# A change to a kernel

A Trainium2 kernel in raw Bass. Each change is traced through the code before it is run; then its result is given, and at the end why.

## The inputs

The reference program's inputs, by name, type and shape:

~~~text
L0_attn_x: float32 [4, 1024, 128]
L0_attn_Wq: float32 [2, 128, 128]
L0_attn_Wk: float32 [128, 128]
L0_attn_Wv: float32 [128, 128]
L0_attn_Wo: float32 [128, 256]
L0_ffn_wg1: float32 [128, 32]
L0_ffn_bg1: float32 [32]
L0_ffn_wg2: float32 [32, 40]
L0_ffn_bg2: float32 [40]
L0_ffn_We: float32 [20, 128, 128]
L0_ffn_be: float32 [20, 128]
L1_attn_W_in: float32 [384, 128]
L1_attn_W_out: float32 [128, 128]
L1_attn_ln_g: float32 [128]
L1_attn_ln_b: float32 [128]
L1_ffn_w1: float32 [4, 128, 512]
L1_ffn_b1: float32 [4, 512]
L1_ffn_w2: float32 [4, 512, 128]
L1_ffn_b2: float32 [4, 128]
L1_ffn_wr: float32 [128, 4]
L1_ffn_br: float32 [4]
L2_attn_q_w: float32 [128, 128]
L2_attn_q_b: float32 [128]
L2_attn_k_w: float32 [128, 128]
L2_attn_k_b: float32 [128]
L2_attn_v_w: float32 [128, 128]
L2_attn_v_b: float32 [128]
L2_attn_out_w: float32 [128, 128]
L2_attn_out_b: float32 [128]
L2_attn_rel_emb: float32 [32, 16]
L2_attn_grep_w: float32 [8, 8]
L2_attn_grep_b: float32 [8]
L2_attn_grep_a: float32 [16]
L2_ffn_w_q: float32 [2048, 128]
L2_ffn_keys: float32 [8, 32, 2, 128]
L2_ffn_expert_down: float32 [1024, 128]
L2_ffn_expert_up: float32 [1024, 128]
L2_ffn_norm_w: float32 [128]
L3_attn_A: float32 [64, 64]
L3_attn_Bm: float32 [128, 64]
L3_attn_W_imp: float32 [128, 64]
L3_attn_W_router: float32 [64, 128]
L3_attn_compress: float32 [64, 128, 128]
L3_attn_K: float32 [4096, 128]
L3_attn_V: float32 [4096, 128]
L3_ffn_gate_w: float32 [8, 128]
L3_ffn_expert_bias: float32 [8]
L3_ffn_w_up: float32 [8, 176, 128]
L3_ffn_w_down: float32 [8, 128, 176]
L3_ffn_shared_w_up: float32 [176, 128]
L3_ffn_shared_w_down: float32 [128, 176]
~~~

## The kernel

This version passes the check below. Parts that the changes do not touch are left out, as marked.

~~~python
from contextlib import ExitStack
import concourse.bass as bass
from concourse import mybir
import numpy as np
F32 = mybir.dt.float32
BF16 = mybir.dt.bfloat16
U32 = mybir.dt.uint32
ALU = mybir.AluOpType
ACT = mybir.ActivationFunctionType
AX = mybir.AxisListType
P = 128
B = 4
T = 1024
TILES = T // P
# ... lines 15 to 18 left out
class Event:
    def __init__(self, room, name, per, unit=1, ahead=False):
        self.sem, self.per, self.unit, self.ahead = room.sem(name), per, unit, int(ahead)
        if ahead:
            room.nc.gpsimd.sem_inc(self.sem, unit)
    def by(self, instruction):
        return instruction.then_inc(self.sem, self.unit)
    def wait(self, eng, it, k, first=0):
        if isinstance(it, int) and it * self.per + k <= 0:
            return
        assert isinstance(it, int) or first * self.per + k + self.ahead > 0, self.sem
        eng.wait_ge(self.sem, (it * self.per + k + self.ahead) * self.unit)
class Ring:
    def __init__(self, room, name, banks, per, ahead=False):
        self.banks, self.per = banks, per
        self.full = Event(room, name + "_full", per, ahead=ahead)
        self.free = Event(room, name + "_free", per, ahead=True)
        self.claimed = self.taken = 0
# ... lines 37 to 43 left out
    def take(self, eng, it):
        n = self.taken
        self.taken += 1
        self.full.wait(eng, it, n + 1)
# ... lines 48 to 50 left out
    def settle(self, eng, it):
        self.free.wait(eng, it, self.taken)
# ... lines 53 to 64 left out
class Steps:
    def __init__(self, eng, sem):
        self.eng, self.sem, self.n = eng, sem, 0
# ... lines 68 to 70 left out
    def settle(self):
        if self.n:
            self.eng.wait_ge(self.sem, self.n)
# ... lines 74 to 76 left out
    def restart(self):
        self.settle()
        if self.n:
            self.eng.sem_clear(self.sem)
        self.n = 0
def bare(eng, passed):
    eng.sem_inc(passed, 1)
class Room:
    def __init__(self, ctx, nc, stage):
        self.ctx, self.nc, self.stage, self.sems = ctx, nc, stage, []
        ctx.callback(self.release)
    def release(self):
        self.nc.clear_and_free_semaphores(self.sems)
    def begin(self):
        self.nc.all_engine_barrier()
        return self.ctx.enter_context(self.nc.Block())
    def sb(self, name, shape, dtype=F32):
        return self.ctx.enter_context(self.nc.sbuf_tensor(f"{self.stage}_{name}", shape, dtype))
    def psum(self, name, shape, dtype=F32):
        return self.ctx.enter_context(self.nc.psum_tensor(f"{self.stage}_{name}", shape, dtype))
    def sem(self, name):
        sem = self.nc.alloc_semaphore(f"{self.stage}_{name}")
        self.sems.append(sem)
        return sem
    def event(self, name, per, unit=1, ahead=False):
# ... lines 102 to 107 stand in the diff
        last = pe.transpose(bank[:, i * P:(i + 1) * P], tile, ident)
    ring.filled(last)
def norm_stats(steps, dve, r, stats, moments):
    n = r.shape[1]
# ... lines 112 to 124 left out
def rsqrt_on_pool(steps, pool, out, value, plus_eps, eps, power):
    steps.link(pool.tensor_tensor(plus_eps, value, eps, ALU.add))
    return pool.tensor_tensor(out, plus_eps, power, ALU.pow)
def spread(ap, axis, count):
    shape = list(ap.shape)
    return ap.unsqueeze(axis).broadcast_to(shape[:axis] + [count] + shape[axis:])
def split_in_three(steps, eng, whole, parts, rest):
    steps.link(eng.tensor_copy(parts(0), whole))
# ... lines 133 to 139 stand in the diff
    with ExitStack() as ctx:
        m = Room(ctx, nc, "att")
        wq = m.sb("wq", [P, HEADS, P]); wqr = m.sb("wqr", [P, HEADS, P])
# ... lines 143 to 145 left out
        ident = m.sb("ident", [P, P]); ident_b = m.sb("ident_b", [P, P], BF16)
        mask_b = m.sb("mask_b", [P, P], BF16); mask_f = m.sb("mask_f", [P, P])
        power = m.sb("power", [P, 1]); eps = m.sb("eps", [P, 1])
# ... lines 149 to 166 left out
        consts = m.event("consts", 0, 16); tables_in = m.event("tables_in", 0, 16); built = m.sem("built"); passed = m.sem("passed")
# ... lines 168 to 184 left out
        loads = [(ident, c["ident"]), (mask_f, c["mask"]), (wq, c["wq"]), (wqr, c["wqr"]), (wk, c["wk"]),
# ... lines 186 to 189 left out
        def _(sp):
            x_proj_in.by(sp.dma_start(x_proj[:], x_in[0]))
            for dst, src in loads:
# ... lines 193 to 198 stand in the diff
                    bare(sp, passed)
                    x_proj_in.by(sp.dma_start(x_proj[:], x_in[following]))
                y_ready.wait(sp, b, 1)
                bare(sp, passed)
                if following is not None:
                    x_res_in.by(sp.dma_start(x_res[:], x_in[following]))
                stored.by(sp.dma_start(x_out[b], y[:]))
            x_res_in.by(sp.dma_start(x_res[:], x_in[0]))
# ... lines 207 to 211 left out
        def _(pool):
            steps = Steps(pool, pool_steps)
            pool.memset(power[:], -0.5).then_inc(built, 1)
            pool.memset(eps[:], LN_EPS).then_inc(built, 1)
            pool.wait_ge(consts.sem, 16 * len(loads))
            pool.tensor_copy(ident_b[:], ident[:]).then_inc(built, 1)
# ... lines 218 to 234 left out
        def _(act):
            with act.Fori(0, B) as b:
# ... lines 237 to 245 left out
                def exps(u):
                    s, keys = u % 2, (u + 1) * P
                    for h in range(HEADS):
                        maxed.wait(act, b, u * HEADS + h + 1)
                        exped.by(act.activation(probs[:, s, h, 0:keys], scores[:, h, 0:keys], ACT.Exp,
                                                bias=neg_max[:, s, h:h + 1],
# ... lines 252 to 266 left out
        def _(dve):
            steps = Steps(dve, dve_steps)
            dve.wait_ge(tables_in.sem, 16 * len(tables))
            with dve.Fori(0, B) as b:
# ... lines 271 to 281 left out
                def maxes(u):
                    s, keys = u % 2, (u + 1) * P
# ... lines 284 to 329 left out
        def _(pe):
            pe.wait_ge(consts.sem, 16 * len(loads))
            pe.wait_ge(built, 4)
            with pe.Fori(0, B) as b:
# ... lines 334 to 349 left out
                def score(u):
                    rotated.wait(pe, b, 3 * (u // PER_HALF + 1))
                    for h in range(HEADS):
                        exped.wait(pe, b, max(0, (u - 1) * HEADS + h + 1))
                        keys = (u + 1) * P
# ... lines 355 to 362 left out
                def transpose_probs(u):
                    for j in range(PAIRS[u]):
# ... lines 365 to 367 left out
                        for k in range(2 * j, min(2 * j + 2, u + 1)):
                            for h in range(HEADS):
                                at = (k % 2) * HEADS * P + h * P
# ... lines 371 to 397 left out
                weigh_values(UNITS - 1)
# ... lines 399 to 414 stand in the diff
        logits = m.sb("logits", [P, TILES, E]); best = m.sb("best", [P, TILES, 8])
# ... lines 416 to 424 left out
        rstd = m.sb("rstd", [P, PER_HALF]); y = m.sb("y", [P, TILES, P])
# ... lines 426 to 432 stand in the diff
        def xT_bank(g): return g + 1
# ... lines 434 to 444 left out
        moments_ready = m.event("moments_ready", HALVES)
# ... lines 446 to 459 stand in the diff
                    bare(sp, passed)
                    x_loaded.by(sp.dma_start(x[:], x_in[following]))
                y_ready.wait(sp, b, 1)
                bare(sp, passed)
                if following is not None:
                    x_again.by(sp.dma_start(x_res[:], x_in[following]))
                stored.by(sp.dma_start(x_out[b], y[:]))
            x_again.by(sp.dma_start(x_res[:], x_in[0]))
# ... lines 468 to 472 left out
        def _(pool):
# ... lines 474 to 480 stand in the diff
            with pool.Fori(0, B) as b:
                for g in range(HALVES):
                    moments_ready.wait(pool, b, g + 1)
                    rstd_ready.by(rsqrt_on_pool(steps, pool, rstd[:], moments[:, :, 1], plus_eps[:],
                                                eps[:], power[:]))
# ... lines 486 to 507 left out
        @block.vector
# ... lines 509 to 515 stand in the diff
                V.emptied(dve.tensor_copy(logits[:].rearrange("p t e -> p (t e)"), bank[:, 0:TILES * E]))
# ... lines 517 to 548 left out
                y_ready.by(finish(HALVES - 1))
# ... lines 550 to 556 stand in the diff
                for g in range(HALVES):
                    transpose_tiles(pe, A, b, [x[:, g * PER_HALF + i, :] for i in range(PER_HALF)], ident[:])
                for g in range(HALVES):
                    bank = A.claim(pe, b)
                    A.free.wait(pe, b, xT_bank(g))
                    A.filled(pe.matmul(bank[0:H, :], wg1[:], xT[:, g * HALF:(g + 1) * HALF], start=True, stop=True))
# ... lines 563 to 585 left out
                for g in range(HALVES):
                    A.free.wait(pe, b, gT_f_bank(g))
                    yT_ready.wait(pe, b, 0)
                    pe.wait_ge(lay_ready, 1)
                    pe.matmul(sums[:, g, :], be[:], gT_f[:, g * HALF:(g + 1) * HALF], start=True, stop=False)
                    for e in range(E + LAG):
                        if e < E:
                            bank = V.claim(pe, b)
                            V.filled(pe.matmul(bank[:], lay[:, e * P:(e + 1) * P], gT[:, g * HALF:(g + 1) * HALF],
                                               start=True, stop=True))
                        if e >= LAG:
                            V.free.wait(pe, b, gated_bank(g, e - LAG))
                            ins = pe.matmul(sums[:, g, :], we[:, e - LAG, :], gated[:, (e - LAG) % (LAG + 1), :],
                                            start=False, stop=e - LAG == E - 1)
                        if g and e == TURN:
                            put_back(g - 1)
# ... lines 602 to 608 stand in the diff
    with ExitStack() as ctx:
        m = Room(ctx, nc, "lin")
        w_in = m.sb("w_in", [P, HALF]); w_out = m.sb("w_out", [P, P]); w_sum = m.sb("w_sum", [P, P])
        gain = m.sb("gain", [P, 1]); shift = m.sb("shift", [P, 1])
        cos = m.sb("cos", [P, TILES, 2 * ROT]); sin = m.sb("sin", [P, TILES, 2 * ROT])
        ident = m.sb("ident", [P, P])
        power = m.sb("power", [P, 2 * TILES]); eps = m.sb("eps", [P, TILES]); eps_l2 = m.sb("eps_l2", [P, 2 * TILES])
# ... lines 616 to 627 left out
        consts = m.event("consts", 0, 16); built = m.sem("built"); passed = m.sem("passed")
# ... lines 629 to 643 left out
        loads = [(w_in, c["w_in"]), (w_out, c["w_out"]), (gain, c["gain"]), (shift, c["shift"]),
# ... lines 645 to 647 left out
        def _(sp):
            x_loaded.by(sp.dma_start(x[:], x_in[0]))
            for dst, src in loads:
                sp.dma_start(dst[:], src).then_inc(consts.sem, 16)
            def next_batch(b, following):
                if following is not None:
                    xn_ready.wait(sp, b, HALVES)
                    bare(sp, passed)
                    x_loaded.by(sp.dma_start(x[:], x_in[following]))
                y_ready.wait(sp, b, 1)
                bare(sp, passed)
                if following is not None:
# ... lines 660 to 665 stand in the diff
            stored.wait(sp, B, 0)
        @block.gpsimd
        def _(pool):
            steps = Steps(pool, pool_steps)
            pool.memset(power[:], -0.5).then_inc(built, 1)
            pool.memset(eps[:], LN_EPS).then_inc(built, 1)
# ... lines 672 to 696 left out
        def _(act):
            act.wait_ge(consts.sem, 16 * len(loads))
            with act.Fori(0, B) as b:
                for g in range(HALVES):
                    bank = A.take(act, b)
                    A.emptied(act.activation(xnT[:, g * HALF:(g + 1) * HALF], bank[:], ACT.Identity,
                                             bias=shift[:], scale=gain[:]))
# ... lines 704 to 714 left out
        def _(dve):
            steps = Steps(dve, dve_steps)
            dve.wait_ge(consts.sem, 16 * len(loads))
# ... lines 718 to 771 left out
        def _(pe):
            pe.wait_ge(consts.sem, 16 * len(loads))
            with pe.Fori(0, B) as b:
# ... lines 775 to 793 left out
                for g in range(HALVES):
# ... lines 795 to 797 left out
                    for i in range(PER_HALF):
                        t = g * PER_HALF + i
                        ins = pe.matmul(bank[:, i * P:(i + 1) * P], qT[:, t * P:(t + 1) * P], w_sum[:],
# ... lines 801 to 816 stand in the diff
        offset = m.sb("offset", [E, P]); idle_all = m.sb("idle_all", [P, P])
# ... lines 818 to 827 left out
# ... lines 828 to 834 stand in the diff
        A = m.ring("A", to_act, 2 * HALVES + HALVES * CHUNKS)
# ... lines 836 to 846 left out
# ... lines 847 to 859 stand in the diff
                    bare(sp, passed)
                    x_loaded.by(sp.dma_start(x[:], x_in[following]))
                y_ready.wait(sp, b, 1)
                bare(sp, passed)
                if following is not None:
                    x_again.by(sp.dma_start(x_res[:], x_in[following]))
                stored.by(sp.dma_start(x_out[b], y[:]))
            x_loaded.by(sp.dma_start(x[:], x_in[0]))
# ... lines 868 to 873 left out
        def _(pool):
            steps = Steps(pool, pool_steps)
            pool.memset(power[:], -0.5).then_inc(built, 1)
            pool.memset(eps[:], LN_EPS).then_inc(built, 1)
            pool.wait_ge(built, 3)
            with pool.Fori(0, B) as b:
                for g in range(HALVES):
                    moments_ready.wait(pool, b, g + 1)
                    rstd_ready.by(rsqrt_on_pool(steps, pool, rstd[:], moments[:, :, 1], plus_eps[:],
                                                eps[:], power[:]))
# ... lines 884 to 890 stand in the diff
                act.activation(gelu_b1[:, own, e], b1[:, own], ACT.Gelu).then_inc(gelu_b1_ready, 1)
            with act.Fori(0, B) as b:
# ... lines 893 to 897 left out
                for n in range(HALVES * CHUNKS):
# ... lines 899 to 906 left out
        def _(dve):
            steps = Steps(dve, dve_steps)
            steps.do(dve.memset(ones[:], 1.0))
            steps.do(dve.memset(logits[:], -3e38))
# ... lines 911 to 917 stand in the diff
# ... lines 918 to 923 left out
            with dve.Fori(0, B) as b:
# ... lines 925 to 966 left out
# ... lines 967 to 973 stand in the diff
                                start=ch == 0, stop=ch == CHUNKS - 1)
            ins.then_inc(idle_full, 1)
            pe.wait_ge(idle_ready, 1)
            pe.matmul(outs[0][:, 0:P], ones[:], idle[:], start=True, stop=True).then_inc(idle_all_full, 1)
            pe.wait_ge(ready, 2)
            with pe.Fori(0, B) as b:
# ... lines 980 to 987 left out
                for n in range(HALVES * CHUNKS + LAG):
# ... lines 989 to 1000 left out
                    if n >= LAG:
# ... lines 1002 to 1012 left out
                        if ch == OFFSETS_AT:
# ... lines 1014 to 1016 left out
                            for i in range(PER_HALF):
                                t = g * PER_HALF + i
                                ins = pe.matmul(bank[:, i * P:(i + 1) * P], gT[:, t * P:(t + 1) * P], offset[:],
# ... lines 1020 to 1026 stand in the diff
    COLS = 3 * P + 2 * HEADS
    K0, V0, G0 = P, 2 * P, 3 * P
    SCALE = float(D) ** -0.5
    with ExitStack() as ctx:
        m = Room(ctx, nc, "rel")
        w = m.sb("w", [P, COLS]); qw = m.sb("qw", [P, P]); bias = m.sb("bias", [P, COLS]); qb = m.sb("qb", [P, P])
# ... lines 1033 to 1036 left out
        power = m.sb("power", [P, S]); eps = m.sb("eps", [P, S])
# ... lines 1038 to 1041 left out
        gate = m.sb("gate", [P, U * S, HEADS, 2]); ga = m.sb("ga", [P, U * S, HEADS]); gb = m.sb("gb", [P, U * S, HEADS])
# ... lines 1043 to 1050 left out
        consts = m.event("consts", 0, 16); built = m.sem("built"); passed = m.sem("passed")
# ... lines 1052 to 1069 left out
        loads = [(w[:, 0:3 * P], c["w"]), (qw[:], c["qw"]), (bias[:, 0:3 * P], c["bias"]), (qb[:], c["qb"]),
# ... lines 1071 to 1077 left out
        def _(sp):
            for dst, src in loads:
                sp.dma_start(dst, src).then_inc(consts.sem, 16)
            def load(i):
                for u in range(U):
                    sp.dma_start(x[:, u], tiles_in[i * U + u]).then_inc(x_loaded.sem, 16)
            def next_tiles(i, following):
                if following is not None:
# ... lines 1086 to 1088 left out
                    load(following)
                y_ready.wait(sp, i, 1)
                bare(sp, passed)
# ... lines 1092 to 1097 stand in the diff
            stored.wait(sp, TILES // U, 0)
        def products_of_values(eng, u, i):
            return eng.tensor_tensor(
# ... lines 1101 to 1104 left out
        def _(pool):
            steps = Steps(pool, pool_steps)
            pool.memset(power[:], -0.5).then_inc(built, 1)
            pool.memset(eps[:], LN_EPS).then_inc(built, 1)
# ... lines 1109 to 1137 left out
        def _(dve):
            steps = Steps(dve, dve_steps)
            dve.wait_ge(consts.sem, 16 * len(loads))
# ... lines 1141 to 1214 left out
        def _(pe):
            pe.wait_ge(consts.sem, 16 * len(loads))
# ... lines 1217 to 1221 left out
            with pe.Fori(0, TILES // U) as it:
# ... lines 1223 to 1233 left out
                for u in range(U):
                    bank = V.claim(pe, it)
                    A.free.wait(pe, it, cT_bank(u))
                    for s in range(S):
                        ins = pe.matmul(bank[:, s * P:(s + 1) * P], cT[:, u, s * P:(s + 1) * P], wo[:],
# ... lines 1239 to 1245 stand in the diff
    SIMS = HEADS * 2 * KEYS
# ... lines 1247 to 1251 left out
    EARLY = 6
# ... lines 1253 to 1262 stand in the diff
        plus_eps = m.sb("plus_eps", [P, PER_HALF]); plus_eps_rms = m.sb("plus_eps_rms", [P, TILES])
        sims = m.sb("sims", [P, TILES, HEADS, 2, KEYS])
        gelu = m.sb("gelu", [P, HALVES, CHUNKS, HALF])
        tops = m.sb("tops", [P, HEADS, 2, TOP]); pairs = m.sb("pairs", [P, HEADS, TOP, TOP])
        best = m.sb("best", [P, HEADS, TOP]); largest = m.sb("largest", [P, HEADS])
        least = m.sb("least", [P, 2, HEADS]); s1 = m.sb("s1", [P, 2, HEADS, KEYS])
        shifted = m.sb("shifted", [P, POOL_SLOTS, E])
        over = m.sb("over", [P, SLOTS, E]); level = m.sb("level", [P, SLOTS, E])
        weighed = m.sb("weighed", [P, 2, CHUNKS, P])
        r = m.sb("r", [P, PER_HALF, P]); stats = m.sb("stats", [P, PER_HALF, 6])
        moments = m.sb("moments", [P, PER_HALF, 2]); rstd = m.sb("rstd", [P, PER_HALF])
        y = m.sb("y", [P, TILES, P])
# ... lines 1275 to 1281 stand in the diff
        BEFORE = HALVES + EARLY + CHUNKS
        def xnT_bank(g): return g + 1
        def sims_bank(t): return HALVES + t + 1 if t < EARLY else BEFORE + t - EARLY + 1
        def gelu_bank(n): return HALVES + EARLY + n + 1 if n < CHUNKS else BEFORE + TILES - EARLY + n - CHUNKS + 1
        C = m.ring("C", weights, TILES)
# ... lines 1287 to 1295 left out
        moments_ready = m.event("moments_ready", HALVES)
# ... lines 1297 to 1304 stand in the diff
            return shifted[:, n % POOL_SLOTS, :]
        def wait_summed(eng, b, n):
            t, h = divmod(n, HEADS)
            if h == HEADS - 1:
                C.full.wait(eng, b, t + 1, first=1)
            else:
                summed.wait(eng, b, t * (HEADS - 1) + h + 1, first=1)
        def over_of(n):
            return over[:, order(n, TWO_TERMS) % SLOTS, :]
        def wait_used(eng, b, n):
            level_ready.wait(eng, b, n + 1, first=1)
            if n % HEADS in TWO_TERMS:
                over_ready.wait(eng, b, order(n, TWO_TERMS) + 1, first=1)
# ... lines 1318 to 1320 left out
        def shift(eng, n):
            t, h = divmod(n, HEADS)
            first = s1[:, t % 2, h, :] if h in TWO_TERMS else sims[:, t, h, 0, :]
            return eng.tensor_tensor(shifted_of(n).rearrange("p (i j) -> p i j", j=KEYS),
                                     spread(first, 2, KEYS), spread(sims[:, t, h, 1, :], 1, KEYS), ALU.add)
        block = m.begin()
# ... lines 1327 to 1334 stand in the diff
                stored.by(sp.dma_start(x_out[n], y[:]))
            def load_again(b, n):
                V.free.wait(sp, b, 0)
                bare(sp, passed)
                x_again.by(sp.dma_start(x_res[:], x_in[n]))
# ... lines 1340 to 1354 left out
        def _(pool):
            steps = Steps(pool, pool_steps)
            pool.memset(power[:], -0.5).then_inc(built, 1)
            pool.memset(eps[:], LN_EPS).then_inc(built, 1)
# ... lines 1359 to 1387 left out
            rsqrt(B, -1)
# ... lines 1389 to 1395 stand in the diff
                    ins = act.activation(square[:, t, :], x[:, t, :], ACT.Square, scale=float(P) ** -0.5,
                                         accum_out=mean_sq[:, t:t + 1])
                squared.by(ins)
            def take_xnT(b):
                for g in range(HALVES):
                    bank = A.take(act, b)
                    A.emptied(act.activation(xnT[:, g * HALF:(g + 1) * HALF], bank[:], ACT.Copy, scale=gain[:]))
# ... lines 1403 to 1443 left out
        def _(dve):
# ... lines 1445 to 1473 left out
            def weigh(b, t):
                C.full.wait(dve, b, t + 1, first=1)
                g, at = divmod(t % TILES, PER_HALF)
                if at == 0:
                    A.free.wait(dve, b, gelu_bank((g + 1) * CHUNKS - 1))
# ... lines 1479 to 1535 left out
            y_ready.by(normalise(B, -1))
# ... lines 1537 to 1543 stand in the diff
            pe.wait_ge(sim_ready, 1)
# ... lines 1545 to 1605 left out
            project_down(0, range(CHUNKS))
            tiles_of(0, False, True)
            with pe.Fori(1, B - 1) as b:
# ... lines 1609 to 1615 stand in the diff
    LEVELS = T.bit_length() - 1
# ... lines 1617 to 1620 left out
    with ExitStack() as ctx:
        m = Room(ctx, nc, "tk")
# ... lines 1623 to 1625 left out
        keys = m.sb("keys", [P, KEYS])
        ident = m.sb("ident", [P, P]); ones = m.sb("ones", [P, P]); ones_n = m.sb("ones_n", [NEURONS, NEURONS])
# ... lines 1628 to 1650 left out
        consts = m.event("consts", 0, 16); big = m.event("big", 0, 16); built = m.sem("built"); passed = m.sem("passed")
# ... lines 1652 to 1664 left out
        S = m.ring("S", to_act, TILES * CHUNKS, ahead=True)
# ... lines 1666 to 1676 left out
        loads = [(bm[:], c["bm"]), (a_first[:], c["a"]), (aT_first[:], c["aT"]), (w_imp[:], c["w_imp"]),
# ... lines 1678 to 1689 left out
        def piece(l, b0, n):
            cols = T >> (l + 1)
            src = source(l)[:, b0:b0 + n, 0:2 * cols].rearrange("s b (c two) -> s b c two", two=2)
# ... lines 1693 to 1697 left out
        def _(sp):
            x_loaded[0].by(sp.dma_start(x_all[:, 0], x_in[0]))
            for dst, src in loads:
                sp.dma_start(dst, src).then_inc(consts.sem, 16)
            for b in range(1, B):
# ... lines 1703 to 1708 stand in the diff
                x_again[g].by(sp.dma_start(x[:, g * PER_HALF:(g + 1) * PER_HALF], x_in[n, :, g * PER_HALF:(g + 1) * PER_HALF]))
            def store(b, n):
                y_ready.wait(sp, b, 0, first=1)
                bare(sp, passed)
                stored.by(sp.dma_start(x_out[n], y[:]))
# ... lines 1714 to 1722 left out
        def _(pool):
            steps = Steps(pool, pool_steps)
            pool.memset(power[:], -0.5).then_inc(built, 1)
            pool.memset(eps[:], LN_EPS).then_inc(built, 1)
            pool.memset(ones[:], 1.0).then_inc(built, 1)
# ... lines 1728 to 1753 left out
        def _(act):
            act.wait_ge(consts.sem, 16 * len(loads))
# ... lines 1756 to 1787 left out
            def q_half(b, g):
                S.full.wait(act, b, (g + 1) * PER_HALF * CHUNKS - TILES * CHUNKS, first=1)
# ... lines 1790 to 1815 left out
        def _(dve):
# ... lines 1817 to 1888 left out
            def select(b, t):
                slot = t % SLOTS
                S.free.wait(dve, b, (t + 1) * CHUNKS)
# ... lines 1892 to 1934 left out
        def _(pe):
            pe.wait_ge(consts.sem, 16 * len(loads))
# ... lines 1937 to 1985 left out
            pe.matmul(to_dve[1][:, 0:B], ones[:], imp_sum[:], start=True, stop=True).then_inc(chain_full, 1)
# ... lines 1987 to 2042 left out
# ... lines 2043 to 2049 stand in the diff
    PARTS = 3
    UNITS = HALVES * PAIRS
    DOWN_LAG = 2
    HIDDEN_SLOTS = 12
# ... lines 2054 to 2068 stand in the diff
        best = m.sb("best", [P, TILES, 8]); rest = m.sb("rest", [P, TILES, E])
        parts = m.sb("parts", [P, TILES, PARTS * E], BF16); partsT = m.sb("partsT", [PARTS * E, T], BF16)
# ... lines 2071 to 2077 left out
        gate_bank = [m.psum("gate_bank", [P, HALF])]
# ... lines 2079 to 2085 stand in the diff
        L = m.ring("L", parts_bank, 1)
# ... lines 2087 to 2093 left out
        moments_ready = m.event("moments_ready", HALVES)
# ... lines 2095 to 2111 stand in the diff
                    bare(sp, passed)
                    x_loaded.by(sp.dma_start(x[:], x_in[following]))
                y_ready.wait(sp, b, 1)
                bare(sp, passed)
                if following is not None:
                    x_again.by(sp.dma_start(x_res[:], x_in[following]))
                stored.by(sp.dma_start(x_out[b], y[:]))
# ... lines 2119 to 2124 left out
        def _(pool):
            steps = Steps(pool, pool_steps)
            pool.memset(power[:], -0.5).then_inc(built, 1)
            pool.memset(eps[:], LN_EPS).then_inc(built, 1)
            pool.wait_ge(built, 2)
            with pool.Fori(0, B) as b:
# ... lines 2131 to 2135 left out
                for g in range(HALVES):
                    moments_ready.wait(pool, b, g + 1)
                    rstd_ready.by(rsqrt_on_pool(steps, pool, rstd[:], moments[:, :, 1], plus_eps[:],
                                                eps[:], power[:]))
# ... lines 2140 to 2146 stand in the diff
                    A.emptied(act.activation(xT[:, g * HALF:(g + 1) * HALF], bank[:], ACT.Copy))
                bank = G.take(act, b)
                G.emptied(act.activation(expo[:], bank[:, 0:TILES * E].rearrange("p (t e) -> p t e", e=E), ACT.Exp, scale=-1.0))
                for n in range(2 * HALVES):
                    units = P if n % 2 == 0 else TAIL
# ... lines 2152 to 2155 left out
                for n in range(UNITS * PER_UNIT):
                    units = 2 * TAIL if n % PER_UNIT == PER_UNIT - 1 else P
# ... lines 2158 to 2160 left out
                    A.emptied(act.activation(relu[0:units, n % (2 * PER_UNIT), :], bank[0:units, :], ACT.Relu))
# ... lines 2162 to 2168 stand in the diff
                G.free.wait(dve, b, 1)
                steps.link(dve.tensor_scalar(expo[:], expo[:], 1.0, None, ALU.add))
                steps.link(dve.reciprocal(score[:], expo[:]))
                steps.link(dve.tensor_tensor(biased[:], score[:], spread(bias[:], 1, TILES), ALU.add))
# ... lines 2173 to 2204 left out
                for u in range(UNITS):
# ... lines 2206 to 2211 left out
                    if u == PAIRS + 1:
                        finish(0)
                    if u == PAIRS + 2:
                        steps.link(normalise(0))
                finish(1)
                y_ready.by(normalise(1))
# ... lines 2218 to 2224 stand in the diff
                for g in range(HALVES):
# ... lines 2226 to 2228 left out
                for t in range(TILES):
                    ins = pe.matmul(bank[:, t * E:(t + 1) * E], xT[:, t * P:(t + 1) * P], gate[:], start=True, stop=True)
# ... lines 2231 to 2322 left out
    E = 20
# ... lines 2324 to 2344 left out
def arrays_experts1(i):
    E, H = 4, 512
# ... lines 2347 to 2353 left out
def arrays_across_batches(i):
    HEADS, D, S = 16, 8, B
# ... lines 2356 to 2369 left out
def arrays_product_keys(i):
    HEADS, DK, KEYS = 8, 128, 32
# ... lines 2372 to 2384 left out
def arrays_routed_experts(i):
    E, HIDDEN = 8, 176
    TAIL = HIDDEN - P
    up = i["L3_ffn_w_up"].transpose(2, 0, 1)
    up_tail = np.zeros((P, E, 2 * TAIL), np.float32)
    up_tail[:, 0::2, 0:TAIL] = up[:, 0::2, P:]
    up_tail[:, 1::2, TAIL:] = up[:, 1::2, P:]
    down = i["L3_ffn_w_down"].transpose(2, 0, 1)
    down_tail = np.concatenate([down[P:, 0::2], down[P:, 1::2]], axis=0)
    lay = np.broadcast_to(np.tile(np.eye(E, dtype=np.float32), (3, 1))[:, :, None], (3 * E, E, P))
# ... lines 2395 to 2400 left out
STAGES = [
    ("attention0", causal_attention_stage, arrays_attention0),
    ("experts0", gelu_gated_experts_stage, arrays_experts0),
    ("attention1", linear_attention_stage, arrays_linear_attention),
    ("experts1", gelu_experts_stage, arrays_experts1),
    ("attention2", across_batches_attention_stage, arrays_across_batches),
    ("product_keys", product_keys_stage, arrays_product_keys),
    ("top_keys", top_keys_stage, arrays_top_keys),
    ("experts3", routed_experts_stage, arrays_routed_experts),
]
# ... lines 2411 to 2418 stand in the diff
    nc = bacc.Bacc("TRN2", target_bir_lowering=False, num_devices=1)
    inputs = {name: np.asarray(a) for name, a in inputs.items()}
    x = inputs["L0_attn_x"].reshape(B, TILES, P, P).transpose(0, 2, 1, 3)
    arrays = {"x_first": np.ascontiguousarray(x)}
    weights = {}
    for name, _, lay in STAGES:
        weights[name] = {}
        for key, a in lay(inputs).items():
            arrays[f"{name}_{key}"] = a = np.ascontiguousarray(a)
            weights[name][key] = nc.dram_tensor(f"{name}_{key}", a.shape, mybir.dt.from_np(a.dtype),
# ... lines 2429 to 2434 left out
~~~

## The check

Each version is built for the chip and then run in the instruction-level simulator with its race detector on. The run must end, and the outputs must be finite and agree with the reference within bounds. A version can fail by a data race, a semaphore race, a deadlock, NaN or inf, wrong values, a read of memory that it has not written, or a refusal by the build. The simulator fills memory that was never written with NaN and refuses most reads of bytes that still belong to an earlier tile.

## Change 1, to the kernel above

~~~diff
--- before.py
+++ after.py
@@ -102,6 +102,16 @@
         return Event(self, name, per, unit, ahead)
     def ring(self, name, banks, per, ahead=False):
         return Ring(self, name, banks, per, ahead)
+class Weights:
+    def __init__(self, ctx, nc, stage, c):
+        room = Room(ctx, nc, stage)
+        self.arrived = room.event("arrived", 0, 16)
+        self.c, self.at = c, {n: room.sb(n, list(c[n].shape)) for n in c}
+    def load(self, sp):
+        for n, dst in self.at.items():
+            sp.dma_start(dst[:], self.c[n]).then_inc(self.arrived.sem, 16)
+    def wait(self, eng):
+        eng.wait_ge(self.arrived.sem, 16 * len(self.at))
 def transpose_tiles(pe, ring, it, tiles, ident):
     bank = ring.claim(pe, it)
     for i, tile in enumerate(tiles):
@@ -133,7 +143,7 @@
     steps.link(eng.tensor_tensor(rest, whole, parts(0), ALU.subtract))
     steps.link(eng.tensor_copy(parts(1), rest))
     return eng.tensor_tensor(parts(2), rest, parts(1), ALU.subtract)
-def causal_attention_stage(nc, x_in, x_out, c):
+def causal_attention_stage(nc, x_in, x_out, c, next_weights):
     HEADS = 2
     UNITS = TILES
     PAIRS = [(u + 2) // 2 for u in range(UNITS)]
@@ -193,6 +203,7 @@
                 sp.dma_start(dst[:], src).then_inc(consts.sem, 16)
             for dst, src in tables:
                 sp.dma_start(dst[:], src).then_inc(tables_in.sem, 16)
+            next_weights.load(sp)
             def next_batch(b, following):
                 if following is not None:
                     A.free.wait(sp, b, xT_bank(HALVES - 1))
@@ -399,16 +410,16 @@
                 project(UNITS - 2)
                 project(UNITS - 1)
         A.close(); V.close()
-def gelu_gated_experts_stage(nc, x_in, x_out, c):
+def gelu_gated_experts_stage(nc, x_in, x_out, fetched):
     E, H = 20, 32
     LAG = 3
     with ExitStack() as ctx:
         m = Room(ctx, nc, "moe0")
-        wg1 = m.sb("wg1", [P, H]); bg1 = m.sb("bg1", [H, 1]); wg2 = m.sb("wg2", [H + 1, E])
-        we = m.sb("we", [P, E, P]); be = m.sb("be", [E, P])
-        lay_f = m.sb("lay_f", [3 * E, E * P]); lay = m.sb("lay", [3 * E, E * P], BF16)
-        join_f = m.sb("join_f", [3 * E, E]); join = m.sb("join", [3 * E, E], BF16)
-        ident = m.sb("ident", [P, P]); ident_b = m.sb("ident_b", [P, P], BF16)
+        wg1, bg1, wg2, we, be, lay_f, join_f, ident = (
+            fetched.at[n] for n in ("wg1", "bg1", "wg2", "we", "be", "lay", "join", "ident"))
+        lay = m.sb("lay", [3 * E, E * P], BF16)
+        join = m.sb("join", [3 * E, E], BF16)
+        ident_b = m.sb("ident_b", [P, P], BF16)
         power = m.sb("power", [P, PER_HALF]); eps = m.sb("eps", [P, PER_HALF])
         x = m.sb("x", [P, TILES, P]); x_res = m.sb("x_res", [P, TILES, P]); xT = m.sb("xT", [P, T])
         hT = m.sb("hT", [H + 1, T])
@@ -426,7 +437,7 @@
         to_act = [m.psum(f"to_act{i}", [P, HALF]) for i in range(2)]
         to_dve = [m.psum(f"to_dve{i}", [P, HALF]) for i in range(4)]
         sums = m.psum("sums", [P, HALVES, HALF])
-        consts = m.event("consts", 0, 16); built = m.sem("built"); passed = m.sem("passed"); lay_ready = m.sem("lay_ready")
+        built = m.sem("built"); passed = m.sem("passed"); lay_ready = m.sem("lay_ready")
         x_loaded = m.event("x_loaded", 1, 16); x_again = m.event("x_again", 1, 16); stored = m.event("stored", 1, 16, ahead=True)
         A = m.ring("A", to_act, HALVES * 3 + 1)
         V = m.ring("V", to_dve, 1 + HALVES * (E + 1))
@@ -446,14 +457,10 @@
         rstd_ready = m.event("rstd_ready", HALVES)
         y_ready = m.event("y_ready", 1)
         dve_steps, pool_steps = m.sem("dve_steps"), m.sem("pool_steps")
-        loads = [(wg1, c["wg1"]), (bg1, c["bg1"]), (wg2, c["wg2"]), (we, c["we"]), (be, c["be"]),
-                 (lay_f, c["lay"]), (join_f, c["join"]), (ident, c["ident"])]
         block = m.begin()
         @block.sync
         def _(sp):
             x_loaded.by(sp.dma_start(x[:], x_in[0]))
-            for dst, src in loads:
-                sp.dma_start(dst[:], src).then_inc(consts.sem, 16)
             def next_batch(b, following):
                 if following is not None:
                     A.full.wait(sp, b, HALVES)
@@ -474,7 +481,7 @@
             steps = Steps(pool, pool_steps)
             pool.memset(power[:], -0.5).then_inc(built, 1)
             pool.memset(eps[:], LN_EPS).then_inc(built, 1)
-            pool.wait_ge(consts.sem, 16 * len(loads))
+            fetched.wait(pool)
             pool.tensor_copy(ident_b[:], ident[:]).then_inc(built, 1)
             pool.tensor_copy(join[:], join_f[:]).then_inc(built, 1)
             pool.wait_ge(built, 5)
@@ -509,7 +516,7 @@
         def _(dve):
             steps = Steps(dve, dve_steps)
             dve.memset(hT[H:H + 1, :], 1.0).then_inc(built, 1)
-            dve.wait_ge(consts.sem, 16 * len(loads))
+            fetched.wait(dve)
             dve.tensor_copy(lay[:], lay_f[:]).then_inc(lay_ready, 1)
             with dve.Fori(0, B) as b:
                 bank = V.take(dve, b)
@@ -550,7 +557,7 @@
                 steps.restart()
         @block.tensor
         def _(pe):
-            pe.wait_ge(consts.sem, 16 * len(loads))
+            fetched.wait(pe)
             pe.wait_ge(built, 5)
             with pe.Fori(0, B) as b:
                 x_loaded.wait(pe, b, 1)
@@ -602,7 +609,7 @@
                     summed.by(ins)
                 put_back(HALVES - 1)
         A.close(); V.close()
-def linear_attention_stage(nc, x_in, x_out, c):
+def linear_attention_stage(nc, x_in, x_out, c, next_weights):
     EPS_L2 = 1e-6
     ROT = 64
     K, Q = 0, 1
@@ -660,6 +667,7 @@
                     x_again.by(sp.dma_start(x_res[:], x_in[following]))
                 stored.by(sp.dma_start(x_out[b], y[:]))
             x_again.by(sp.dma_start(x_res[:], x_in[0]))
+            next_weights.load(sp)
             with sp.Fori(0, B - 1) as b:
                 next_batch(b, b + 1)
             next_batch(B - 1, None)
@@ -801,16 +809,16 @@
                                         start=True, stop=True)
                     V.filled(ins)
         A.close(); V.close()
-def gelu_experts_stage(nc, x_in, x_out, c):
+def gelu_experts_stage(nc, x_in, x_out, fetched):
     E, H = 4, 512
     CHUNKS = E * H // P
     PER_EXPERT = H // P
     LAG = 2
     with ExitStack() as ctx:
         m = Room(ctx, nc, "moe1")
-        w1 = m.sb("w1", [P, CHUNKS, P]); b1 = m.sb("b1", [P, CHUNKS]); w2 = m.sb("w2", [P, CHUNKS, P])
-        b2 = m.sb("b2", [E, P]); wr = m.sb("wr", [P, E]); br = m.sb("br", [P, E])
-        ident = m.sb("ident", [P, P]); ones = m.sb("ones", [E, P])
+        w1, b1, w2, b2, wr, br, ident = (
+            fetched.at[n] for n in ("w1", "b1", "w2", "b2", "wr", "br", "ident"))
+        ones = m.sb("ones", [E, P])
         power = m.sb("power", [P, PER_HALF]); eps = m.sb("eps", [P, PER_HALF])
         gelu_b1 = m.sb("gelu_b1", [P, CHUNKS, E])
         idle = m.sb("idle", [E, P])
@@ -828,7 +836,7 @@
         to_act = [m.psum(f"to_act{i}", [P, HALF]) for i in range(3)]
         to_dve = [m.psum("to_dve", [P, HALF])]
         outs = [m.psum(f"outs{i}", [P, HALF]) for i in range(PER_HALF)]
-        consts = m.event("consts", 0, 16); built = m.sem("built"); passed = m.sem("passed")
+        built = m.sem("built"); passed = m.sem("passed")
         gelu_b1_ready, idle_full, idle_ready, idle_all_full, ready = (
             m.sem(n) for n in ("gelu_b1_ready", "idle_full", "idle_ready", "idle_all_full", "ready"))
         x_loaded = m.event("x_loaded", 1, 16); x_again = m.event("x_again", 1, 16); stored = m.event("stored", 1, 16, ahead=True)
@@ -847,13 +855,9 @@
         rstd_ready = m.event("rstd_ready", HALVES)
         y_ready = m.event("y_ready", 1)
         dve_steps, pool_steps = m.sem("dve_steps"), m.sem("pool_steps")
-        loads = [(w1, c["w1"]), (b1, c["b1"]), (w2, c["w2"]), (b2, c["b2"]), (wr, c["wr"]), (br, c["br"]),
-                 (ident, c["ident"])]
         block = m.begin()
         @block.sync
         def _(sp):
-            for dst, src in loads:
-                sp.dma_start(dst[:], src).then_inc(consts.sem, 16)
             def next_batch(b, following):
                 if following is not None:
                     A.full.wait(sp, b, HALVES)
@@ -884,7 +888,7 @@
                 steps.restart()
         @block.scalar
         def _(act):
-            act.wait_ge(consts.sem, 16 * len(loads))
+            fetched.wait(act)
             act.wait_ge(ready, 1)
             for e in range(E):
                 own = slice(e * PER_EXPERT, (e + 1) * PER_EXPERT)
@@ -911,7 +915,7 @@
             steps.do(dve.memset(gelu_b1[:], 0.0))
             steps.settle()
             dve.sem_inc(ready, 1)
-            dve.wait_ge(consts.sem, 16 * len(loads))
+            fetched.wait(dve)
             dve.wait_ge(idle_full, 1)
             steps.link(dve.tensor_tensor(idle[:], to_dve[0][0:E, 0:P], b2[:], ALU.add))
             steps.link(dve.tensor_tensor(offset[:], b2[:], idle[:], ALU.subtract))
@@ -967,7 +971,7 @@
                 steps.restart()
         @block.tensor
         def _(pe):
-            pe.wait_ge(consts.sem, 16 * len(loads))
+            fetched.wait(pe)
             pe.wait_ge(gelu_b1_ready, E)
             for ch in range(CHUNKS):
                 ins = pe.matmul(to_dve[0][0:E, 0:P], gelu_b1[:, ch, :], w2[:, ch, :],
@@ -1020,7 +1024,7 @@
                                                 start=True, stop=True)
                             V.filled(ins)
         A.close(); V.close(); O.close()
-def across_batches_attention_stage(nc, x_in, x_out, c):
+def across_batches_attention_stage(nc, x_in, x_out, c, next_weights):
     HEADS, D = 16, 8
     U = 2
     S = B
@@ -1092,6 +1096,7 @@
                 for u in range(U):
                     sp.dma_start(tiles_out[i * U + u], y[:, u]).then_inc(stored.sem, 16)
             load(0)
+            next_weights.load(sp)
             with sp.Fori(0, TILES // U - 1) as i:
                 next_tiles(i, i + 1)
             next_tiles(TILES // U - 1, None)
@@ -1239,7 +1244,7 @@
                                         start=True, stop=True)
                     V.filled(ins)
         A.close(); V.close()
-def product_keys_stage(nc, x_in, x_out, c):
+def product_keys_stage(nc, x_in, x_out, fetched):
     HEADS, KEYS, TOP, E = 8, 32, 8, 1024
     CHUNKS = E // P
     PER_TILE = CHUNKS // PER_HALF
@@ -1253,10 +1258,10 @@
     POOL_SLOTS = 8
     with ExitStack() as ctx:
         m = Room(ctx, nc, "pk")
-        wq = m.sb("wq", [P, 2 * HEADS, P]); keys = m.sb("keys", [P, 2 * HEADS, KEYS])
+        wq, keys, down, up, gain, ident = (
+            fetched.at[n] for n in ("wq", "keys", "down", "up", "gain", "ident"))
         w_sim = m.sb("w_sim", [P, SIMS])
-        down = m.sb("down", [P, E]); up = m.sb("up", [P, CHUNKS, P]); gain = m.sb("gain", [P, 1])
-        ident = m.sb("ident", [P, P]); power = m.sb("power", [P, TILES]); eps = m.sb("eps", [P, TILES])
+        power = m.sb("power", [P, TILES]); eps = m.sb("eps", [P, TILES])
         eps_rms = m.sb("eps_rms", [P, TILES])
         x = m.sb("x", [P, TILES, P]); x_res = m.sb("x_res", [P, TILES, P]); xn = m.sb("xn", [P, TILES, P]); xnT = m.sb("xnT", [P, T])
         square = m.sb("square", [P, TILES, P]); mean_sq = m.sb("mean_sq", [P, TILES]); inv = m.sb("inv", [P, TILES])
@@ -1275,7 +1280,7 @@
         to_act = [m.psum(f"to_act{i}", [P, HALF]) for i in range(2)]
         weights = [m.psum(f"weights{i}", [P, CHUNKS * P]) for i in range(2)]
         to_dve = [m.psum(f"to_dve{i}", [P, HALF]) for i in range(2)]
-        consts = m.event("consts", 0, 16); built = m.sem("built"); passed = m.sem("passed")
+        built = m.sem("built"); passed = m.sem("passed")
         sim_full = m.sem("sim_full"); sim_ready = m.sem("sim_ready")
         x_loaded = m.event("x_loaded", 1, 16); x_again = m.event("x_again", 1, 16); stored = m.event("stored", 1, 16, ahead=True)
         A = m.ring("A", to_act, HALVES + TILES + HALVES * CHUNKS)
@@ -1297,8 +1302,6 @@
         rstd_ready = m.event("rstd_ready", HALVES)
         y_ready = m.event("y_ready", 1)
         dve_steps, pool_steps = m.sem("dve_steps"), m.sem("pool_steps")
-        loads = [(wq, c["wq"]), (keys, c["keys"]), (down, c["down"]), (up, c["up"]), (gain, c["gain"]),
-                 (ident, c["ident"])]
         def order(n, heads):
             return n // HEADS * len(heads) + heads.index(n % HEADS)
         def shifted_of(n):
@@ -1327,8 +1330,6 @@
         @block.sync
         def _(sp):
             x_loaded.by(sp.dma_start(x[:], x_in[0]))
-            for dst, src in loads:
-                sp.dma_start(dst[:], src).then_inc(consts.sem, 16)
             def end_of_batch(b, n):
                 y_ready.wait(sp, b, 0, first=1)
                 bare(sp, passed)
@@ -1389,7 +1390,7 @@
             steps.restart()
         @block.scalar
         def _(act):
-            act.wait_ge(consts.sem, 16 * len(loads))
+            fetched.wait(act)
             def squares(b, k):
                 x_loaded.wait(act, b, k + 1)
                 for t in range(TILES):
@@ -1537,7 +1538,7 @@
             steps.restart()
         @block.tensor
         def _(pe):
-            pe.wait_ge(consts.sem, 16 * len(loads))
+            fetched.wait(pe)
             for n in range(2 * HEADS):
                 ins = pe.matmul(to_dve[0][:, n * KEYS:(n + 1) * KEYS], wq[:, n, :], keys[:, n, :], start=True, stop=True)
             ins.then_inc(sim_full, 1)
@@ -1609,7 +1610,7 @@
                 tiles_of(b, True, True)
             tiles_of(B - 1, True, False)
             project_up(B, -1)
-def top_keys_stage(nc, x_in, x_out, c):
+def top_keys_stage(nc, x_in, x_out, c, next_weights):
     STATE, NEURONS, KEYS, TOP = 64, 64, 4096, 8
     CHUNKS = KEYS // HALF
     SQUEEZES = P * NEURONS // HALF
@@ -1703,6 +1704,7 @@
                 x_loaded[b].by(sp.dma_start(x_all[:, b], x_in[b]))
             for dst, src in big_loads:
                 sp.dma_start(dst, src).then_inc(big.sem, 16)
+            next_weights.load(sp)
             def load_half(g, b, n):
                 r_ready.wait(sp, b, g + 1 - HALVES, first=1)
                 bare(sp, passed)
@@ -2043,7 +2045,7 @@
             for t in range(-MIX_LAG, 0):
                 mix(B, t)
         X.close(); U.close(); L.close(); S.close(); CA.close(); CD.close(); Q.close()
-def routed_experts_stage(nc, x_in, x_out, c):
+def routed_experts_stage(nc, x_in, x_out, fetched):
     E, HIDDEN = 8, 176
     TAIL = HIDDEN - P
     PAIRS = E // 2
@@ -2054,15 +2056,12 @@
     PER_UNIT = 3
     with ExitStack() as ctx:
         m = Room(ctx, nc, "moe3")
-        gate = m.sb("gate", [P, E]); bias = m.sb("bias", [P, E])
-        up32 = m.sb("up32", [P, E, P]); up_tail32 = m.sb("up_tail32", [P, E, 2 * TAIL])
-        down32 = m.sb("down32", [P, E, P]); down_tail32 = m.sb("down_tail32", [2 * TAIL, PAIRS, P])
+        gate, bias, up32, up_tail32, down32, down_tail32, shared_up, shared_down, shared_down_tail, lay32, ident = (
+            fetched.at[n] for n in ("gate", "bias", "up", "up_tail", "down", "down_tail", "shared_up", "shared_down", "shared_down_tail", "lay", "ident"))
         up = m.sb("up", [P, E, P], BF16); up_tail = m.sb("up_tail", [P, E, 2 * TAIL], BF16)
         down = m.sb("down", [P, E, P], BF16); down_tail = m.sb("down_tail", [2 * TAIL, PAIRS, P], BF16)
-        shared_up = m.sb("shared_up", [P, HIDDEN]); shared_down = m.sb("shared_down", [P, P])
-        shared_down_tail = m.sb("shared_down_tail", [TAIL, P])
-        lay32 = m.sb("lay32", [PARTS * E, E, P]); lay = m.sb("lay", [PARTS * E, E, P], BF16)
-        ident = m.sb("ident", [P, P]); ident16 = m.sb("ident16", [P, P], BF16)
+        lay = m.sb("lay", [PARTS * E, E, P], BF16)
+        ident16 = m.sb("ident16", [P, P], BF16)
         power = m.sb("power", [P, PER_HALF]); eps = m.sb("eps", [P, PER_HALF]); plus_eps = m.sb("plus_eps", [P, PER_HALF])
         x = m.sb("x", [P, TILES, P]); x_res = m.sb("x_res", [P, TILES, P]); xT = m.sb("xT", [P, T])
         expo = m.sb("expo", [P, TILES, E]); score = m.sb("score", [P, TILES, E]); biased = m.sb("biased", [P, TILES, E])
@@ -2079,7 +2078,7 @@
         parts_bank = [gate_bank[0][:].bitcast(BF16)[0:PARTS * E, :]]
         scores_wide = [m.psum(f"scores_wide{i}", [P, HALF]) for i in range(2)]
         outs = [m.psum(f"outs{i}", [P, HALF]) for i in range(HALVES)]
-        consts = m.event("consts", 0, 16); built = m.sem("built"); passed = m.sem("passed"); cast = m.sem("cast")
+        built = m.sem("built"); passed = m.sem("passed"); cast = m.sem("cast")
         x_loaded = m.event("x_loaded", 1, 16); x_again = m.event("x_again", 1, 16); stored = m.event("stored", 1, 16, ahead=True)
         A = m.ring("A", to_act, HALVES + 2 * HALVES + UNITS * PER_UNIT)
         G = m.ring("G", gate_bank, 1)
@@ -2095,17 +2094,12 @@
         rstd_ready = m.event("rstd_ready", HALVES)
         y_ready = m.event("y_ready", 1)
         dve_steps, pool_steps = m.sem("dve_steps"), m.sem("pool_steps")
-        loads = [(gate, c["gate"]), (bias, c["bias"]), (up32, c["up"]), (up_tail32, c["up_tail"]), (down32, c["down"]),
-                 (down_tail32, c["down_tail"]), (shared_up, c["shared_up"]), (shared_down, c["shared_down"]),
-                 (shared_down_tail, c["shared_down_tail"]), (lay32, c["lay"]), (ident, c["ident"])]
         casts = [(up, up32), (up_tail, up_tail32), (down, down32), (down_tail, down_tail32), (lay, lay32),
                  (ident16, ident)]
         block = m.begin()
         @block.sync
         def _(sp):
             x_loaded.by(sp.dma_start(x[:], x_in[0]))
-            for dst, src in loads:
-                sp.dma_start(dst[:], src).then_inc(consts.sem, 16)
             def next_batch(b, following):
                 if following is not None:
                     A.full.wait(sp, b, HALVES)
@@ -2140,7 +2134,7 @@
                 steps.restart()
         @block.scalar
         def _(act):
-            act.wait_ge(consts.sem, 16 * len(loads))
+            fetched.wait(act)
             with act.Fori(0, B) as b:
                 for g in range(HALVES):
                     bank = A.take(act, b)
@@ -2162,7 +2156,7 @@
         @block.vector
         def _(dve):
             steps = Steps(dve, dve_steps)
-            dve.wait_ge(consts.sem, 16 * len(loads))
+            fetched.wait(dve)
             for dst, src in casts:
                 dve.tensor_copy(dst[:], src[:]).then_inc(cast, 1)
             with dve.Fori(0, B) as b:
@@ -2218,7 +2212,7 @@
                 steps.restart()
         @block.tensor
         def _(pe):
-            pe.wait_ge(consts.sem, 16 * len(loads))
+            fetched.wait(pe)
             pe.wait_ge(cast, len(casts))
             with pe.Fori(0, B) as b:
                 x_loaded.wait(pe, b, 1)
@@ -2411,8 +2405,12 @@
 def build(nc, x_first, x_last, weights):
     between = [nc.dram_tensor(f"x_after_{name}", (B, P, TILES, P), F32, kind="Internal").ap() for name, _, _ in STAGES[:-1]]
     at = [x_first] + between + [x_last]
-    for n, (name, stage, _) in enumerate(STAGES):
-        stage(nc, at[n], at[n + 1], weights[name])
+    for n in range(0, len(STAGES), 2):
+        (name, attention, _), (following, experts, _) = STAGES[n:n + 2]
+        with ExitStack() as ctx:
+            fetched = Weights(ctx, nc, following, weights[following])
+            attention(nc, at[n], at[n + 1], weights[name], fetched)
+            experts(nc, at[n + 1], at[n + 2], fetched)
 def kernel(**inputs):
     import concourse.bacc as bacc
     from concourse.bass_utils import run_bass_kernel_spmd
~~~

### Trace

1. Hunks, in the diff's order.
- New class `Weights`: a `Room` of its own, one semaphore `arrived`, one F32 SBUF buffer per entry of `c`, a `load` on SP and a `wait`.
- `causal_attention_stage`: new argument; `next_weights.load(sp)` after the `tables` loads.
- `gelu_gated_experts_stage`: eight buffers come from `fetched.at`; `consts`, `loads` and the SP loop go; waits on Pool, DVE and PE change.
- `linear_attention_stage`: load after `x_again`'s first DMA.
- `gelu_experts_stage`: seven buffers fetched; waits on ACT, DVE and PE change.
- `across_batches_attention_stage`: load after `load(0)`.
- `product_keys_stage`: six buffers fetched; waits on ACT and PE change.
- `top_keys_stage`: load after `big_loads`.
- `routed_experts_stage`: eleven buffers fetched; waits on ACT, DVE and PE change.
- `build`: stages run in pairs under an outer `ExitStack`.

2. Pairing. `range(0, len(STAGES), 2)` with 8 stages gives n = 0, 2, 4, 6. The pairs are attention0/experts0, attention1/experts1, attention2/product_keys and top_keys/experts3. Every first member gained `next_weights` and every second takes `fetched`. At n = 0, `at[0]`, `at[1]`, `at[2]` are used; at n = 6, `at[6]`, `at[7]`, `at[8]`. `at` has 1 + 7 + 1 = 9 entries, so index 8 is `x_last`. The chain of DRAM tensors is intact.

3. Semaphore count. `arrived` is an event with `per` 0, but `load` and `wait` use its `.sem` directly. Each DMA adds 16. For experts0 the printed unpacking names 8 entries, so the full value is 128; for experts1 7 and 112; for product_keys 6 and 96; for experts3 11 and 176. If a dictionary held an entry not named there, both `load` and `wait` would still use `len(self.at)`, so the counts would agree. The Trainium skill's DMA page warns that a partial value shared by several DMAs names no particular DMA as landed. Here the wait is for the total of all of them, so no subset can satisfy it.

4. Can the semaphore be cleared between load and wait? `Room.release` clears `self.sems` of that Room only. The attention Room "att" has its own list; `arrived` is in the list of the Room made in `Weights`, whose callback is on the outer `ctx`. Attention's `with ExitStack()` closes inside the call, so it clears only its own. `arrived` is cleared after `experts(...)` returns, that is after its Block has ended. Engines that wait `arrived` do so in that Block. It remains allocated during attention, so no other Room can receive the same semaphore. Closed by `ctx.callback(self.release)` being given the outer context.

5. Can the fetched bytes be overwritten? The buffers are entered on the outer context before attention's buffers and leave after experts'. Attention's and experts' buffers are therefore allocated while these are live and cannot share their bytes. For the second pair, the new buffers may cover bytes of experts0. Their DMAs are issued inside the Block of attention1, after `m.begin()` ran `all_engine_barrier()`. Earlier readers sit in a Block before that, and SP's own stores of y are waited through `stored` in the stages where it is printed (`stored.wait(sp, B, 0)`). The tails of some SP blocks are left out; they are unchanged.

6. First reads in experts0. Pool copies `ident` and `join_f` after `fetched.wait(pool)`; DVE copies `lay_f` after `fetched.wait(dve)`; PE waits before `wg1`, `we`, `be`, `wg2`. ACT's section is left out and not altered. Its operand `bg1` belongs to a step fed by a PE matmul through ring A, and PE has waited `arrived`, so the order carries through `A.filled`. The constants that remain, `built` at 5, count power, eps, ident_b, join and hT: five increments, none removed.

7. First reads in experts1. ACT waits before `b1[:, own]` in the Gelu activation; DVE before `b2`; PE before `w2`. `ready`, `gelu_b1_ready` and `idle_full` keep their increments. Is there a cycle, now that SP no longer loads? The DMAs were issued in attention1's Block and need nothing from experts1, so `arrived` reaches 112 regardless. Closed.

8. First reads in product_keys. PE waits before `wq[:, n, :]` and `keys`; ACT before `gain`. DVE and Pool had no printed wait replaced; `down` and `up` are weights, with `up` shaped for a matmul and `down` for the projection that PE makes. A consumer on another engine would follow PE's or ACT's results. In experts3, DVE waits before the six `casts`, and `bias` is read later on the same DVE; PE waits both `arrived` and `cast` at 6; ACT waits too.

9. Names against keys. "lay" becomes `lay_f`, "join" `join_f`; in experts3 the tuple order is gate, bias, up32, up_tail32, down32, down_tail32, shared_up, shared_down, shared_down_tail, lay32, ident, matched by "gate", "bias", "up", "up_tail", "down", "down_tail", "shared_up", "shared_down", "shared_down_tail", "lay", "ident". Eleven to eleven. The local bf16 `up`, `down`, `lay` then come from "moe3", distinct from the fetched F32 ones. Shapes: `list(c[n].shape)` follows the source that the former DMA matched; for example "lay" in experts3 is [24, 8, 128], equal to [PARTS*E, E, P]. `up_tail` is [128, 8, 96] float32. No DMA casts, so SP may issue it.

10. Tensor names. The Room's stage is `following`, so the SBUF buffer is "experts0_wg1", while the DRAM input is `f"{name}_{key}"`, also "experts0_wg1". Formerly the prefix was "moe0". Does the builder refuse one name in two memories? The printed lines do not settle this, and the Trainium skill does not say. It stays open as a risk of a refusal.

11. Space. The experts' stages hold the same buffers as before. The attention stages grow. For experts0: we 10,240 bytes, lay 10,240, be 512, ident 512, and small ones, about 22 KB per partition. experts1: 8,192 + 8,192 + 512 + 512 plus small, about 17 KB. product_keys: 8,192 + 2,048 + 4,096 + 4,096 + 512 + 4, about 19 KB. experts3: 4,096 + 3,072 + 4,096 + 2,048 + 704 + 512 + 512 + 4,096 + 512 plus 64, 19,712 bytes. Attention totals cannot be formed, their buffers being mostly left out. The tightest candidate is top_keys, with `keys` 16 KiB among unseen others; open as a second risk.

12. SP order in the attention stages. The new DMAs follow the stage's own initial loads and carry no wait, so SP issues them and goes on. They add nothing to `consts`, `tables_in`, `big` or `x_loaded`, so existing thresholds keep their meaning. In-flight weights at the end of attention touch only their own buffers and `arrived`.

13. Weighing. Ordering, counts, lifetimes and operands close. The riskiest new access is PE's first read of fetched weights in the stage after their DMA, closed by `fetched.wait(pe)` on the full total. What stays open is the build: the shared names of step 10 and the unseen space of top_keys. No printed line turns either into a failure, so the forecast is a pass, with refusal by the build as the main alternative.

Verdict before the run: it passes the check (chance of passing: 60 in 100).

### Result

The version was refused by the build.

~~~text
ValueError: Tensor name 'experts0_wg1' already used (TensorDebugInfo(tensor_name='experts0_wg1', format='NC', shape=VecI64([128, 32])))
  line 2430, in kernel: build(nc, x_first, x_last, weights)
  line 2411, in build: fetched = Weights(ctx, nc, following, weights[following])
  line 109, in __init__: self.c, self.at = c, {n: room.sb(n, list(c[n].shape)) for n in c}
  line 94, in sb: return self.ctx.enter_context(self.nc.sbuf_tensor(f"{self.stage}_{name}", shape, dtype))
~~~

## Trying a fix

Step 10 left this open as a risk of a refusal, and the message settles it. `Weights.__init__` asks `sb` for "experts0_wg1", the stage name `experts0` joined to the key `wg1`, while `kernel` had already declared the DRAM input `f"{name}_{key}"` under that same name. The SBUF prefix has to differ for all four pairs.

~~~diff
--- before.py
+++ after.py
@@ -105,5 +105,5 @@
 class Weights:
     def __init__(self, ctx, nc, stage, c):
-        room = Room(ctx, nc, stage)
+        room = Room(ctx, nc, f"{stage}_fetched")
         self.arrived = room.event("arrived", 0, 16)
         self.c, self.at = c, {n: room.sb(n, list(c[n].shape)) for n in c}
~~~

Every fetched buffer and the semaphore now carry a name such as "experts0_fetched_wg1", which neither a DRAM input nor another Room prefix printed here yields. Counts, waits and lifetimes stay as they were. The first fault stopped the build at the first buffer, so the space of step 11 is still untested: up to about 22 KB per partition is added to an attention stage, and `top_keys_stage` may overflow. Chance of passing: 72 in 100.

The patched version passed the check.

The run confirms that the longer stage name removes the refusal for all four pairs, and that the buffers of step 11 fit, those beside `top_keys_stage` included. The patched version was not run on a chip. The patch cures the fault for the check: only the build objected, and with new names the program is built and runs to correct outputs. It gives up no overlap and no part of the change.

## Why change 1 failed

The rule comes from the message: `nc.sbuf_tensor`, called with a name as `sb` does here, is refused when that tensor name is already used. That the holder is the DRAM weight follows from the code, since `kernel` declares the weights before `build` is called.

Before the change the eight buffers were requested through `Room(ctx, nc, "moe0")`, whose prefix differs from the `STAGES` name; the other experts' stages used "moe1", "pk" and "moe3" in the same way.

On a chip. The build refuses this version, so no program exists and nothing reaches a chip.

The trace in hindsight. Step 10 formed both names and left their equality open as a risk; step 13 then forecast a pass because "No printed line turns either into a failure". The weight given to it was too low. The printed code showed a sign: every `Room` prefix printed ("att", "moe0", "lin", "moe1", "rel", "pk", "tk", "moe3") differs from its `STAGES` name, and the change was the first to reuse one. No printed line states the uniqueness rule across DRAM and SBUF; the message, read with the code, shows it.

Step 11 left the space of `top_keys_stage` as a second open risk. The patched version allocates the same buffers under other names and passed, so the space suffices and this was no fault.

In step 6, "five increments" for `built` is right: `power`, `eps`, `ident_b`, `join` and `hT`. The patched version keeps the buffers, counts and waits that steps 3 to 8 describe.

Step 13 names the right wait. PE's first read of fetched weights is closed by `fetched.wait(pe)`, which stands in all four experts' stages; `fetched.wait(pool)` is added only in `gelu_gated_experts_stage`, where it comes before Pool's copies. Step 12 is too wide where it says that the new DMAs follow the stage's own initial loads: in `causal_attention_stage` the first load of `x_res`, and in `top_keys_stage` the first loads of `x`, are issued after `next_weights.load(sp)`. This slip does not bear on the refusal.

To carry over. When a change allocates buffers under a new prefix, expand the full name string and compare it with every other name that the build creates, DRAM inputs included. A collision found that way deserves the forecast where the buffer is requested as `sb` does here, since `nc.sbuf_tensor` called so refuses a name already used.
